# A change to a kernel

A Trainium2 kernel in raw Bass. Each change is traced through the code before it is run; then its result is given, and at the end why.

## The inputs

From the reference program:

~~~python
kernel_name = 'mk_gnn_preln_d2_gnn_r8_703ef8'
~~~

The reference program's inputs, by name, type and shape:

~~~text
x: float32 [6250, 256]
src: int32 [106250]
dst: int32 [106250]
edge_weight: float32 [106250]
L0_gnn_ln6_g: float32 [256]
L0_gnn_ln6_b: float32 [256]
L0_gnn_W6: float32 [256, 256]
L0_gnn_b6: float32 [256]
L0_gnn_ln7_g: float32 [256]
L0_gnn_ln7_b: float32 [256]
L0_gnn_W7: float32 [256, 256]
L0_gnn_b7: float32 [256]
L0_gnn_Wp: float32 [256, 256]
L0_gnn_bp: float32 [256]
L1_gnn_gat_W: float32 [256, 256]
L1_gnn_att_src: float32 [4, 64]
L1_gnn_att_dst: float32 [4, 64]
L1_gnn_gat_bias: float32 [256]
L1_gnn_prelu1_a: float32 [256]
L1_gnn_Wq: float32 [256, 256]
L1_gnn_bq: float32 [256]
L1_gnn_Wk: float32 [256, 256]
L1_gnn_bk: float32 [256]
L1_gnn_Wv: float32 [256, 256]
L1_gnn_bv: float32 [256]
L1_gnn_Wskip: float32 [256, 256]
L1_gnn_bskip: float32 [256]
L1_gnn_prelu2_a: float32 [256]
~~~

## The kernel

This version passes the check below. Parts that the changes do not touch are left out, as marked.

~~~python
from contextlib import ExitStack
import concourse.bass as bass
from concourse import mybir
F32 = mybir.dt.float32
I32 = mybir.dt.int32
ALU = mybir.AluOpType
ACT = mybir.ActivationFunctionType
P = 128
N = 6250
E = 106250
D = 256
H = 4
HC = D // H
U = 8
GE = U * P
NG = -(-E // GE)
NC = NG * U
NT = -(-N // P)
NP = NT * P
NW = NP + P
NB = 8
NBG = 4
ROW = 260
# ... lines 24 to 27 left out
IOA = bass.IndirectOffsetOnAxis
WINDOW_FITS = "a group's windows end less than P nodes after the next group's first node"
class Shared:
    pass
class Tally:
    def __init__(self, eng, sem):
        self.eng, self.sem, self.base, self.k = eng, sem, 0, 0
    def at(self, base):
        self.base, self.k = base, 0
    def chain(self, ins):
        self.k += 1
        ins.then_inc(self.sem, 1)
        self.eng.wait_ge(self.sem, self.base + self.k)
        return ins
def semaphores(nc, c, tag):
    sems = []
    def release():
        nc.clear_and_free_semaphores(sems)
        nc.all_engine_barrier()
    def sem(name):
        sems.append(nc.alloc_semaphore(tag + name))
        return sems[-1]
    c.callback(release)
# ... lines 51 to 59 stand in the diff
    with ExitStack() as c:
        sb = lambda n, s, d=F32: c.enter_context(nc.sbuf_tensor("in_" + n, s, d))
        sem = semaphores(nc, c, "in_")
        pt = c.enter_context(nc.psum_tensor("in_ps", [P, 4, 512], F32))
        dstR, nxtR = sb("dstR", [P, NC], I32), sb("nxtR", [P, NC], I32)
        hiI = sb("hiI", [P, NC], I32)
        rowsI = sb("rowsI", [NG, 3, GE], I32)
        rowsF = sb("rowsF", [NG, 3, GE])
        mks = sb("mks", [NG, 4, GE])
        endI, endF = sb("endI", [1, 2, NC + 1], I32), sb("endF", [1, 2, NC + 1])
        con, sgl, rf = sb("con", [1, NC + 1]), sb("sgl", [1, NC]), sb("rf", [1, NC])
        d0i = sb("d0i", [1, NG + 1], I32)
        d0f = sb("d0f", [1, NG + 1])
        spn = sb("spn", [1, NG], I32)
        rem = sb("rem", [1, NG + 1], I32)
        remf = sb("remf", [1, NG + 1])
        nwf, zero, incl, bas = (sb(n, [1, NG]) for n in ("nwf", "zero", "incl", "bas"))
        gw = sb("gw", [P, 2, D])
        zrow = sb("zrow", [P, D + 1])
        gwT, att, wqT, wkb, bqc = (sb("gwT", [P, 2, D]), sb("att", [P, 2, 2 * H]), sb("wqT", [P, 2, D]),
                                   sb("wkb", [P, 2, D + 1]), sb("bqc", [P, 2]))
        s_set, s_ld, s_w, s_v, s_cast, s_pe, s_st, s_seg, s_rd = (
            sem(n) for n in ("set", "ld", "w", "v", "cast", "pe", "st", "seg", "rd"))
        block = c.enter_context(nc.Block())
        @block.gpsimd
        def _(pool):
            nc.gpsimd.memset(m.ident[:], 0.0).then_inc(s_set, 1)
            nc.gpsimd.memset(m.ones[:], 1.0)
# ... lines 88 to 94 left out
            nc.gpsimd.affine_select(out=m.ident[:], in_=m.ident[:], compare_op=ALU.not_equal, fill=1.0,
                                    base=0, pattern=[[-1, P]], channel_multiplier=1).then_inc(s_set, 1)
        @block.sync
        def _(sp):
            sp.dma_start(dstR[:], a["dst_cols"]).then_inc(s_ld, 16)
            sp.dma_start(nxtR[:], a["next_cols"]).then_inc(s_ld, 16)
            for k in range(3):
                sp.dma_start(rowsI[:, k, :], a["dst_flat"][k:k + NC * P].rearrange("(g e) -> g e", e=GE)).then_inc(s_ld, 16)
            with nc.allow_non_contiguous_dma(reason="first destination of each group"):
                sp.dma_start(d0i[0:1, 0:NG], a["dst_flat"][1:1 + NC * P].rearrange("(a g e) -> a g e", a=1, e=GE)[:, :, 0]).then_inc(s_ld, 16)
# ... lines 105 to 115 left out
            for k, n in enumerate(m.ROWS):
                sp.dma_start(m.rows[:, k, :], a[n].partition_broadcast(P)).then_inc(s_w, 16)
# ... lines 118 to 120 left out
            sp.dma_start(m.ad[NP:NW, :], zrow[:, 0:H]).then_inc(s_st, 16)
            sp.dma_start(m.qk[NP:NW, :], zrow[:]).then_inc(s_st, 16)
            sp.wait_ge(s_seg, 1)
            sp.dma_start(m.masks.rearrange("k (g e) -> g k e", e=GE), mks[:]).then_inc(s_st, 16)
            sp.dma_start(m.dstf.rearrange("(g e) -> g e", e=GE), rowsF[:, 1, :]).then_inc(s_st, 16)
# ... lines 126 to 128 left out
        def _(dve):
# ... lines 130 to 136 left out
            y.chain(nc.vector.scalar_tensor_tensor(m.loF[:], m.hiF[:], -float(P), m.dstF[:], ALU.mult, ALU.add))
# ... lines 138 to 143 left out
            y.chain(nc.vector.tensor_scalar(mks[:], mks[:], -BIG, None, ALU.mult))
# ... lines 145 to 147 left out
            y.chain(nc.vector.tensor_tensor(spn[:], d0i[0:1, 1:NG + 1], d0i[0:1, 0:NG], ALU.subtract))
# ... lines 149 to 152 left out
            y.chain(nc.vector.tensor_scalar(nwf[:], spn[:], 1.0, None, ALU.add))
            y.chain(nc.vector.memset(zero[:], 0.0))
            y.chain(nc.vector.tensor_tensor_scan(incl[:], nwf[:], zero[:], 0.0, ALU.add, ALU.add))
            y.chain(nc.vector.tensor_tensor(bas[:], incl[:], nwf[:], ALU.subtract))
# ... lines 157 to 159 left out
            y.chain(nc.vector.tensor_tensor(con[0:1, 0:NC], endF[0:1, 0, 0:NC], endF[0:1, 1, 0:NC], ALU.is_equal))
            y.chain(nc.vector.tensor_tensor(sgl[:], endF[0:1, 0, 0:NC], endF[0:1, 1, 1:NC + 1], ALU.is_equal))
            y.chain(nc.vector.tensor_scalar(m.cont[:], con[0:1, 0:NC], -1.0, BIG, ALU.add, ALU.mult))
# ... lines 163 to 165 left out
            fv = m.runf[:].rearrange("a (g h v) -> a g h v", h=H, v=U + 1)
            bv = m.runb[:].rearrange("a (g h u) -> a g h u", h=H, u=U)
            y.chain(nc.vector.tensor_tensor(rf[:], con[0:1, 0:NC], sgl[:], ALU.mult))
            y.chain(nc.vector.tensor_scalar(rf[:], rf[:], -1.0, BIG, ALU.add, ALU.mult))
            for h in range(H):
                y.chain(nc.vector.tensor_copy(fv[:, :, h, 1:U + 1], of(rf)))
            y.chain(nc.vector.tensor_tensor(rf[:], con[0:1, 1:NC + 1], sgl[:], ALU.mult))
            y.chain(nc.vector.tensor_scalar(rf[:], rf[:], -1.0, BIG, ALU.add, ALU.mult))
            for h in range(H):
# ... lines 175 to 182 left out
            nc.vector.tensor_scalar(m.rcol[:], pt[:, 1, 0:NG], m.iotap[:, 0:1], None, ALU.is_equal).then_inc(s_rd, 1)
            dve.wait_ge(s_w, 16 * NWL)
            dve.wait_ge(s_pe, 2)
            gv = m.gw[:, :, 0:H * (HC + 1)].rearrange("p k (h c) -> p k h c", h=H)
            for k in range(2):
                nc.vector.tensor_copy(gv[:, k, :, 0:HC], gw[:, k, :].rearrange("p (h c) -> p h c", h=H))
                nc.vector.tensor_copy(gv[:, k, :, HC], pt[:, 0, 16 * k:16 * k + H])
                nc.vector.tensor_copy(m.gw[:, k, H * (HC + 1):AGW], pt[:, 0, 16 * k + H:16 * k + 2 * H])
            dve.wait_ge(s_pe, 3)
            for k in range(2):
                nc.vector.tensor_scalar(m.wqk[:, k, :], pt[:, 2 + k, 0:D + 1], float(D) ** -0.5, None, ALU.mult)
            dve.wait_ge(s_pe, 4)
            y.chain(nc.vector.tensor_scalar(m.bqk[:], pt[0:1, 1, 0:D + 1], float(D) ** -0.5, None, ALU.mult))
        @block.tensor
        def _(pe):
            pe.wait_ge(s_set, 3)
            pe.wait_ge(s_cast, 1)
            nc.tensor.matmul(pt[:, 0, 0:NG], m.ones[0:1, :], d0f[0:1, 0:NG], start=True, stop=True)
            nc.tensor.matmul(pt[:, 1, 0:NG], m.ones[0:1, :], remf[0:1, 0:NG], start=True, stop=True).then_inc(s_pe, 1)
# ... lines 202 to 216 left out
def degrees(nc, m):
    with ExitStack() as c:
        sb = lambda n, s, d=F32: c.enter_context(nc.sbuf_tensor("dg_" + n, s, d))
        sem = semaphores(nc, c, "dg_")
        lo, hi = sb("lo", [P, U, P]), sb("hi", [P, U, NT])
        deg, sd, pos = sb("deg", [P, NT]), sb("sd", [P, NT]), sb("pos", [P, NT])
        zero = sb("zero", [P, P])
        ps = c.enter_context(nc.psum_tensor("dg_ps", [P, 512], F32))
        s_z, s_oh, s_mm, s_v, s_sd = (sem(n) for n in ("z", "oh", "mm", "v", "sd"))
        block = c.enter_context(nc.Block())
        @block.gpsimd
        def _(pool):
            nc.gpsimd.memset(zero[:], 0.0).then_inc(s_z, 1)
        @block.vector
        def _(dve):
            y = Tally(dve, s_v)
            with dve.Fori(0, NG) as g:
                for u in range(U):
                    dve.wait_ge(s_mm, g * U + u + 1)
                    nc.vector.tensor_scalar(lo[:, u, :], m.iota[:], m.loF[:, bass.ds(g * U + u, 1)], None, ALU.is_equal)
                    nc.vector.tensor_scalar(hi[:, u, :], m.iota[:, 0:NT], m.hiF[:, bass.ds(g * U + u, 1)],
                                            m.wF[:, bass.ds(g * U + u, 1)], ALU.is_equal, ALU.mult).then_inc(s_oh, 1)
            dve.wait_ge(s_mm, NC + U + 1)
            y.chain(nc.vector.tensor_scalar(deg[:], ps[:, 0:NT], 1.0, None, ALU.add))
# ... lines 241 to 244 left out
            y.chain(nc.vector.tensor_tensor(m.dis[:], sd[:], pos[:], ALU.mult))
        @block.scalar
        def _(act):
# ... lines 248 to 250 left out
        def _(pe):
            pe.wait_ge(s_z, 1)
            pe.sem_inc(s_mm, U)
            nc.tensor.matmul(ps[:, 0:NT], zero[:], zero[:, 0:NT], start=True, stop=False)
            with pe.Fori(0, NG) as g:
                for u in range(U):
                    pe.wait_ge(s_oh, g * U + u + 1)
                    nc.tensor.matmul(ps[:, 0:NT], lo[:, u, :], hi[:, u, :], start=False, stop=False).then_inc(s_mm, 1)
            nc.tensor.matmul(ps[:, 0:NT], zero[:], zero[:, 0:NT], start=False, stop=True).then_inc(s_mm, 1)
def first_rows(nc, m, x):
    B = 7
    assert NT % B == 0
    with ExitStack() as c:
        sb = lambda n, s, d=F32: c.enter_context(nc.sbuf_tensor("fr_" + n, s, d))
        sem = semaphores(nc, c, "fr_")
        xb, hb, nb = sb("x", [P, B, D]), sb("h", [P, B, D]), sb("n", [P, B, D])
        st, mv, sd, r = sb("st", [P, B, 6]), sb("mv", [P, B, 2]), sb("sd", [P, B]), sb("r", [P, B])
        s_ld, s_v, s_a, s_st, s_go = (sem(n) for n in ("ld", "v", "a", "st", "go"))
# ... lines 269 to 272 left out
        def _(sp):
            with sp.Fori(0, NT // B) as t:
                sp.dma_start(xb[:], rows(x)[:, bass.ds(t * B, B), :]).then_inc(s_ld, 16)
                sp.wait_ge(s_v, t * K + K)
                sp.dma_start(rows(m.h0)[:, bass.ds(t * B, B), :], hb[:]).then_inc(s_st, 16)
                sp.dma_start(rows(m.t1)[:, bass.ds(t * B, B), :], nb[:]).then_inc(s_st, 16)
                sp.wait_ge(s_st, t * 32 + 32)
                hold(m, sp)
        @block.scalar
        def _(act):
            with act.Fori(0, NT // B) as t:
# ... lines 284 to 290 left out
        def _(dve):
            y = Tally(dve, s_v)
            with dve.Fori(0, NT // B) as t:
                y.at(t * K)
                dve.wait_ge(s_ld, t * 16 + 16)
                for part in (0, 1):
# ... lines 297 to 300 left out
                    hold(m, dve)
# ... lines 302 to 306 left out
                    if part == 1:
                        y.chain(nc.vector.tensor_tensor(r[:], r[:], m.dis[:, bass.ds(t * B, B)], ALU.mult))
                    for j in range(B):
                        last = nc.vector.tensor_scalar((hb, nb)[part][:, j, :], src[:, j, :], mv[:, j, 0:1], r[:, j:j + 1],
                                                       ALU.subtract, ALU.mult)
# ... lines 312 to 314 left out
                y.chain(nc.vector.tensor_tensor(nb[:], nb[:], m.row("g6").unsqueeze(1).broadcast_to([P, B, D]), ALU.mult))
                for j in range(B):
                    last = nc.vector.scalar_tensor_tensor(nb[:, j, :], m.row("c6"), m.dis[:, bass.ds(t * B + j, 1)], nb[:, j, :],
                                                          ALU.mult, ALU.add)
# ... lines 319 to 323 left out
def feed_indices(nc, m, sp, g, b, cur, s_cur, s_done):
    sp.wait_ge(s_done, g + 1)
    sp.dma_start(cur[:, b, :], m.srcI[:, bass.ds(g * U, U)]).then_inc(s_cur[b], 16)
def gather_rows(nc, m, pool, cur, G, width, table, s_cur, s_g, nb):
    with pool.Fori(0, NG // nb) as t:
        for b in range(nb):
            pool.wait_ge(s_cur[b], 16 * t + 16)
            hold(m, pool)
# ... lines 332 to 334 left out
def store_windows(nc, m, act, d0, nwin, base, width, ps, stage, s_ohu, s_st, s_ev):
    with act.Fori(0, nwin) as i:
        act.wait_ge(s_ohu, (base + i + 2) * U)
        act.wait_ge(s_st, (base + i) * 16 + 16)
        nc.scalar.activation(stage[:, 0:width], ps[:, 0:width], ACT.Copy).then_inc(s_ev, 1)
        act.wait_ge(s_ev, base + i + 2)
        act.dma_start(m.agg[bass.ds(window_start(nc, d0, i), P), 0:width], stage[:, 0:width]).then_inc(s_st, 16)
def gcn_pass(nc, m, tag, table):
    with ExitStack() as c:
        sb = lambda n, s, d=F32: c.enter_context(nc.sbuf_tensor(tag + n, s, d))
        sem = semaphores(nc, c, tag)
        G, cur = sb("G", [P, NBG, U, D]), sb("cur", [P, NBG, U], I32)
        rel, oh = sb("rel", [P, U]), sb("oh", [P, U, P])
        S, scol, stage = sb("S", [P, P]), sb("scol", [P, 1]), sb("stage", [P, D])
        ps = c.enter_context(nc.psum_tensor(tag + "ps", [P, 512], F32))
        s_cur = [sem(f"cur{b}") for b in range(NBG)]
        s_g = [sem(f"gath{b}") for b in range(NBG)]
        s_zero, s_rel, s_oh, s_ohu, s_S, s_y, s_ev, s_st, s_done = (
            sem(n) for n in ("zero", "rel", "oh", "ohu", "S", "y", "ev", "st", "done"))
        block = c.enter_context(nc.Block())
        @block.sync
        def _(sp):
            with sp.Fori(0, NG // NBG) as t:
                for b in range(NBG):
                    feed_indices(nc, m, sp, t * NBG + b, b, cur, s_cur, s_done)
        @block.gpsimd
        def _(pool):
            nc.gpsimd.memset(S[:], 0.0)
            nc.gpsimd.memset(stage[:], 0.0).then_inc(s_zero, 1)
            gather_rows(nc, m, pool, cur, G, D, table, s_cur, s_g, NBG)
        @block.vector
        def _(dve):
            dve.wait_ge(s_zero, 1)
# ... lines 368 to 374 stand in the diff
                dve.wait_ge(s_y, g + base + 1)
                nc.vector.tensor_copy(scol[:], m.rcol[:, bass.ds(g, 1)]).then_inc(s_y, 1)
                hold(m, dve)
                with dve.Fori(0, nwin) as i:
                    dve.wait_ge(s_rel, g + base + i + 2)
                    for u in range(U):
                        dve.wait_ge(s_ohu, (base + i) * U + u + 1)
                        nc.vector.tensor_scalar(oh[:, u, :], m.iota[:], rel[:, u:u + 1],
                                                m.wF[:, bass.ds(g * U + u, 1)],
                                                ALU.is_equal, ALU.mult).then_inc(s_oh, 1)
                    dve.wait_ge(s_ohu, (base + i + 1) * U)
                    dve.wait_ge(s_y, g + base + i + 2)
                    nc.vector.tensor_copy(S[:, 0:1], scol[:]).then_inc(s_S, 1)
                    dve.wait_ge(s_S, base + i + 1)
                    nc.vector.memset(scol[:], 0.0).then_inc(s_y, 1)
                    dve.wait_ge(s_oh, (base + i + 1) * U)
                    nc.vector.tensor_scalar(rel[:], rel[:], float(P), None, ALU.subtract).then_inc(s_rel, 1)
        @block.tensor
        def _(pe):
# ... lines 394 to 400 stand in the diff
                        pe.wait_ge(s_ev, base + i + 1)
                        for u in range(U):
                            if u == U - 1:
                                pe.wait_ge(s_S, base + i + 1)
                                nc.tensor.matmul(ps[:, 0:D], S[:], stage[:], start=False, stop=False)
                            pe.wait_ge(s_oh, (base + i) * U + u + 1)
                            nc.tensor.matmul(ps[:, 0:D], oh[:, u, :], G[:, b, u, :],
                                             start=(u == 0), stop=(u == U - 1)).then_inc(s_ohu, 1)
        @block.scalar
        def _(act):
            act.sem_inc(s_ev, 1)
# ... lines 412 to 422 stand in the diff
    for k in range(NB):
        body(k, k)
    with eng.Fori(1, NG // NB) as t:
        for b in range(NB):
            body(t * NB + b, b)
    for k in (NG, NG + 1):
        body(k, k % NB)
def softmax_pass(nc, m, tag, table, win_table, gat):
    HH = H if gat else 1
    HU = HH * U
    WW = H if gat else D + 1
    AW = AGW if gat else D + 1
    SW = HC + 1 if gat else D + 1
    MA = 1 if gat else U
    NA = 1 if gat else 4
    KA, KW = (3 if gat else 2), 3
    KC, KX = (4 if gat else 2), 3
    K1, K2, K3 = 2, 10, 2
    with ExitStack() as c:
        sb = lambda n, s, d=F32: c.enter_context(nc.sbuf_tensor(tag + n, s, d))
        sem = semaphores(nc, c, tag)
# ... lines 444 to 450 stand in the diff
        L = sb("L", [P, NB, HH, U])
        Lp, p, z = (sb(n, [P, HH, U]) for n in ("Lp", "p", "z"))
        F, M = sb("F", [HU, P]), sb("M", [HU, 2, P])
        ends = sb("ends", [1, HH, U + 1])
        run = sb("run", [1, HH, U + 1])
        nf, Tf, Tl, Tm = (sb(n, [1, HH, U]) for n in ("nf", "Tf", "Tl", "Tm"))
        dif, fac = sb("dif", [1, HH]), sb("fac", [1, HH])
        junk = sb("junk", [P, D + 1])
        rel, oh = sb("rel", [P, U]), sb("oh", [P, U, P])
        S, scol, stage = sb("S", [P, HH, P]), sb("scol", [P, HH]), sb("stage", [P, AW])
        psA = psb("psA", [P, NA, 512])
# ... lines 462 to 480 stand in the diff
                feed_indices(nc, m, sp, b, b, cur, s_cur, s_done)
            with sp.Fori(0, NG // NB) as t:
# ... lines 483 to 491 stand in the diff
                        sp.dma_start(win[:], win_table[bass.ds(window_start(nc, d0, i), P), 0:WW]).then_inc(s_win, 16)
                    sp.wait_ge(s_s3, g + 1)
                    for h in range(HH):
                        sp.dma_start(mk[h * U:h * U + U, b % 2, :, :],
                                     m.masks[:, bass.ds(g * GE, GE)].rearrange("k (u e) -> u k e", e=P)).then_inc(s_mk[b % 2], 16)
            for b in range(LEAD):
                sp.wait_ge(s_cur[b], 16 * (NG // NB + 1))
        @block.gpsimd
        def _(pool):
            nc.gpsimd.memset(ends[:], -BIG)
            nc.gpsimd.memset(Tl[:], -BIG)
            nc.gpsimd.memset(S[:], 0.0)
            nc.gpsimd.memset(stage[:], 0.0).then_inc(s_zero, 1)
            gather_rows(nc, m, pool, cur, G, ROW, table, s_cur, s_g, NB)
        @block.vector
# ... lines 507 to 519 stand in the diff
                ya.at(g * KA + 4 + n * KW)
                if gat:
                    dve.wait_ge(s_pa, n + 2)
                    ya.chain(nc.vector.tensor_tensor(uh(L[:, b]), uh(L[:, b]), psA[:, 0, 0:HU].rearrange("p (u h) -> p u h", h=H), ALU.add))
                else:
                    for u in range(U):
                        dve.wait_ge(s_pa, n * U + u + 2)
                        if u:
                            dve.wait_ge(s_pu, n * U + u + NA)
                        nc.vector.tensor_tensor_reduce(out=junk[:], in0=G[:, b, u, 0:D + 1], in1=psA[:, u % NA, 0:D + 1],
                                                       scale=1.0, scalar=0.0, op0=ALU.mult, op1=ALU.add,
                                                       accum_out=Lp[:, 0, u:u + 1]).then_inc(s_pu, 1)
                    dve.wait_ge(s_pu, n * U + U + NA)
                    ya.chain(nc.vector.tensor_tensor(L[:, b], L[:, b], Lp[:], ALU.add))
# ... lines 534 to 540 stand in the diff
                        ya.chain(nc.vector.tensor_copy(uh(L[:, b]), heads(G[:, b, :, :])[:, :, :, HC]))
# ... lines 542 to 549 stand in the diff
                    dve.wait_ge(s_fl, g + 1)
                    dve.wait_ge(s_fac, g + 1)
                    first, last = (psX[:, j * HU:j * HU + HU].rearrange("a (h u) -> a h u", h=HH) for j in (0, 1))
                    cont = m.cont[0:1, bass.ds(g * U, U)].unsqueeze(1).broadcast_to([1, HH, U])
                    y2.chain(nc.vector.tensor_copy(ends[:, :, 1:U + 1], last))
                    y2.chain(nc.vector.tensor_tensor_scan(flat(run[:]), m.runf[0:1, bass.ds(g * H * (U + 1), HH * (U + 1))],
                                                          flat(ends[:]), -BIG, ALU.add, ALU.max))
                    y2.chain(nc.vector.tensor_tensor(nf[:], run[:, :, 0:U], cont, ALU.add))
                    y2.chain(nc.vector.tensor_tensor(nf[:], nf[:], first, ALU.max))
                    back = m.runb[0:1, bass.ds(g * H * U, HH * U)]
                    y2.chain(nc.vector.tensor_tensor_scan(flat(Tf[:])[:, ::-1], back, flat(nf[:])[:, ::-1], -BIG, ALU.add, ALU.max))
                    y2.chain(nc.vector.tensor_tensor(Tl[:, :, 0:U - 1], Tf[:, :, 1:U], cont[:, :, 1:U], ALU.add))
                    y2.chain(nc.vector.tensor_tensor(Tm[:], Tl[:], run[:, :, 1:U + 1], ALU.max))
                    y2.chain(nc.vector.tensor_tensor(dif[:], ends[:, :, 0], Tf[:, :, 0], ALU.subtract))
                    y2.chain(nc.vector.tensor_scalar(dif[:], dif[:], 0.0, None, ALU.min))
# ... lines 565 to 573 stand in the diff
                    with dve.If(nwin > 1):
                        with dve.Fori(1, nwin) as i:
                            spread(k, base + i, b)
                            logits(k, base + i, b)
                    ya.at(k * KA + 2 + (base + nwin) * KW)
                    if gat:
# ... lines 580 to 587 stand in the diff
                    dve.wait_ge(s_mk[b % 2], (k - b % 2) * (8 * HH) + 16 * HH)
# ... lines 589 to 607 stand in the diff
                    nc.vector.tensor_copy(pw[:, :, :, HC], uh(p[:]))
# ... lines 609 to 615 stand in the diff
                assert k0 == KC, k0
                if not gat:
                    dve.wait_ge(s_p, g + 1)
                hold(m, dve)
                with dve.Fori(0, nwin) as i:
                    yc.at(g * KC + k0 + (base + i) * KX)
                    for u in range(U):
                        dve.wait_ge(s_ohu, (base + i) * U + u + 1)
                        if gat:
                            nc.vector.tensor_scalar(oh[:, u, :], m.iota[:], rel[:, u:u + 1], None, ALU.is_equal).then_inc(s_oh, 1)
                        else:
                            nc.vector.tensor_scalar(oh[:, u, :], m.iota[:], rel[:, u:u + 1], p[:, 0, u:u + 1],
                                                    ALU.is_equal, ALU.mult).then_inc(s_oh, 1)
                        if u == U - 2:
                            yc.chain(nc.vector.tensor_copy(S[:, :, 0], scol[:]))
                            dve.sem_inc(s_S, 1)
                    yc.chain(nc.vector.memset(scol[:], 0.0))
                    dve.wait_ge(s_oh, (base + i + 1) * U)
                    yc.chain(nc.vector.tensor_scalar(rel[:], rel[:], float(P), None, ALU.subtract))
                    assert yc.k == KX
            skewed(dve, body)
        @block.tensor
# ... lines 638 to 647 stand in the diff
                        for u in range(U):
                            if gat:
                                last = nc.tensor.matmul(psA[:, 0, u * H:u * H + H], ohT[:, u * P:u * P + P], win[:], start=True, stop=True)
                            else:
                                pe.wait_ge(s_pu, (base + i) * U + u + 1)
                                nc.tensor.matmul(psA[:, u % NA, 0:WW], ohT[:, u * P:u * P + P], win[:],
# ... lines 654 to 670 stand in the diff
                    with pe.Fori(0, nwin2) as i:
                        pe.wait_ge(s_ev, base2 + i + 1)
                        for u in range(U):
                            if u == U - 1:
                                pe.wait_ge(s_S, base2 + i + 1)
                                for h in range(HH):
                                    nc.tensor.matmul(ps[:, h * SW:h * SW + SW], S[:, h, :], stage[:, h * SW:h * SW + SW],
                                                     start=False, stop=False)
# ... lines 679 to 695 stand in the diff
            act.sem_inc(s_ev, 1)
            act.sem_inc(s_done, NB)
            act.sem_inc(s_st, 16)
            act.sem_inc(s_fac, 1)
            def body(k, factors=True, sums=True):
                if factors:
# ... lines 702 to 708 stand in the diff
                    act.wait_ge(s_ohu, (base + nwin + 1) * U)
                    act.sem_inc(s_done, 1)
            body(1, sums=False)
# ... lines 712 to 718 stand in the diff
    with ExitStack() as c:
        sb = lambda n, s, d=F32: c.enter_context(nc.sbuf_tensor(tag + n, s, d))
        sem = semaphores(nc, c, tag)
        psb = lambda n, s: c.enter_context(nc.psum_tensor(tag + n, s, F32))
        parts = body(nc, m, sb, sem, psb)
        block = c.enter_context(nc.Block())
        @block.sync
        def _(sp):
            with sp.Fori(0, NT) as t:
                parts["sp"](sp, t)
        @block.scalar
        def _(act):
            with act.Fori(0, NT) as t:
                parts["act"](act, t)
        @block.vector
        def _(dve):
            with dve.Fori(0, NT) as t:
                parts["dve"](dve, t)
        @block.tensor
        def _(pe):
            with pe.Fori(0, NT) as t:
                parts["pe"](pe, t)
def tile(table, t, width=D, at=0):
    return table[bass.ds(t * P, P), at:at + width]
def two_transposes(nc, m, psT, src):
    for k in range(2):
        last = nc.tensor.transpose(psT[:, k * P:k * P + P], src[:, k * P:k * P + P], m.ident[:])
    return last
def products(nc, m, pe, act, t, s, psT, psO, lt, rounds):
    R = len(rounds)
    for j, (src, rhs, n) in enumerate(rounds):
        if pe is not None:
            pe.wait_ge(s.ready, t * R + j + 1)
            for k in range(2):
                last = nc.tensor.transpose(psT[:, k * P:k * P + P], src[:, k * P:k * P + P], m.ident[:])
            last.then_inc(s.turned, 1)
            pe.wait_ge(s.copied, t * R + j + 1)
            for k in range(2):
                last = nc.tensor.matmul(psO[:, 0:n], lt[:, k * P:k * P + P], rhs[:, k, 0:n], start=(k == 0), stop=(k == 1))
            last.then_inc(s.product, 1)
        else:
            act.wait_ge(s.turned, t * R + j + 1)
            nc.scalar.activation(lt[:], psT[:, 0:D], ACT.Copy).then_inc(s.copied, 1)
def gcn_nodes(layer):
    def body(nc, m, sb, sem, psb):
        ag, tt_, res, o1, o2 = (sb(n, [P, D]) for n in ("ag", "tt", "res", "o1", "o2"))
        xin, hb, nb, lt = (sb(n, [P, D]) for n in ("xin", "hb", "nb", "lt"))
        t3 = sb("t3", [P, AGW])
        st, mv, sd, r = sb("st", [P, 6]), sb("mv", [P, 2]), sb("sd", [P, 1]), sb("r", [P, 1])
        psT, psO = psb("psT", [P, 512]), psb("psO", [P, 512])
        s = Shared()
        s.loaded, s.stored, s.chained, s.ready, s.turned = (sem(n) for n in ("loaded", "stored", "chained", "ready", "turned"))
        s.copied, s.product, s.variance, s.deviation, s.result = (
            sem(n) for n in ("copied", "product", "variance", "deviation", "result"))
# ... lines 773 to 776 left out
        R = len(rounds)
        KV = 10
        def sp_part(sp, t):
# ... lines 780 to 783 left out
            if layer == 1:
# ... lines 785 to 787 left out
                hold(m, sp)
            else:
                sp.dma_start(tile(m.xa, t), o2[:]).then_inc(s.stored, 16)
                sp.dma_start(tile(m.t3, t, ROW), t3[:, 0:ROW]).then_inc(s.stored, 16)
                sp.dma_start(tile(m.ad, t, H), t3[:, ROW:AGW]).then_inc(s.stored, 16)
                sp.wait_ge(s.stored, t * 48 + 48)
                hold(m, sp)
        def dve_part(dve, t):
            y = Tally(dve, s.chained)
            y.at(t * KV)
            dve.wait_ge(s.loaded, t * (48 if layer == 1 else 64) + (48 if layer == 1 else 64))
            y.chain(nc.vector.tensor_tensor(ag[:], ag[:], tt_[:], ALU.add))
            dve.sem_inc(s.ready, 1)
            dve.wait_ge(s.product, t * R + 1)
            y.chain(nc.vector.scalar_tensor_tensor(o1[:], psO[:, 0:D], m.dis[:, bass.ds(t, 1)], bias, ALU.mult, ALU.add))
            y.chain(nc.vector.scalar_tensor_tensor(o1[:], o1[:], 0.0, res[:], ALU.max, ALU.add))
            if layer == 2:
                dve.sem_inc(s.ready, 1)
            src = o1
            if layer == 2:
                dve.wait_ge(s.product, t * R + 2)
                y.chain(nc.vector.tensor_tensor(o2[:], psO[:, 0:D], m.row("bp"), ALU.add))
                y.chain(nc.vector.tensor_tensor(o2[:], o2[:], xin[:], ALU.add))
                src = o2
            y.chain(nc.vector.bn_stats(st[:], src[:]))
            hold(m, dve)
            y.chain(nc.vector.bn_aggr(mv[:], st[:]))
            dve.sem_inc(s.variance, 1)
            dve.wait_ge(s.deviation, t + 1)
            y.chain(nc.vector.reciprocal(r[:], sd[:]))
            if layer == 1:
                y.chain(nc.vector.tensor_tensor(r[:], r[:], m.dis[:, bass.ds(t, 1)], ALU.mult))
                y.chain(nc.vector.tensor_scalar(nb[:], o1[:], mv[:, 0:1], r[:, 0:1], ALU.subtract, ALU.mult))
                y.chain(nc.vector.tensor_tensor(nb[:], nb[:], m.row("g7"), ALU.mult))
                y.chain(nc.vector.scalar_tensor_tensor(o2[:], m.row("c7"), m.dis[:, bass.ds(t, 1)], nb[:],
                                                       ALU.mult, ALU.add))
                dve.sem_inc(s.result, 1)
            else:
                y.chain(nc.vector.tensor_scalar(nb[:], o2[:], mv[:, 0:1], r[:, 0:1], ALU.subtract, ALU.mult))
                y.chain(nc.vector.tensor_scalar(hb[:], nb[:], 0.0, None, ALU.max))
                dve.sem_inc(s.ready, 1)
            assert y.k == KV, y.k
        def pe_part(pe, t):
            products(nc, m, pe, None, t, s, psT, psO, lt, rounds)
        def act_part(act, t):
            for j in range(R):
                act.wait_ge(s.turned, t * R + j + 1)
                nc.scalar.activation(lt[:], psT[:, 0:D], ACT.Copy).then_inc(s.copied, 1)
# ... lines 836 to 841 left out
        return dict(sp=sp_part, dve=dve_part, pe=pe_part, act=act_part)
    return body
def gat_nodes(nc, m, sb, sem, psb):
    ag, own, ad = sb("ag", [P, AGW]), sb("own", [P, ROW]), sb("ad", [P, H])
    v, v2 = sb("v", [P, D]), sb("v2", [P, D])
    t4, lt, q = sb("t4", [P, ROW]), sb("lt", [P, D]), sb("q", [P, D + 1])
    mx, ls, m2, ab, sm, rs = (sb(n, [P, H]) for n in ("mx", "ls", "m2", "ab", "sm", "rs"))
    e = sb("e", [P, 2, H])
    psT, psO = psb("psT", [P, 512]), psb("psO", [P, 512])
    s_set, s_loaded, s_stored, s_chained, s_exps, s_exp, s_ready, s_turned, s_copied, s_product, s_q = (
        sem(n) for n in ("set", "loaded", "stored", "chained", "exps", "exp", "ready", "turned", "copied", "product", "q"))
    KV = 20
    hv = lambda t_: t_[:, 0:H * (HC + 1)].rearrange("p (h c) -> p h c", h=H)
    wide = lambda t_: t_[:].rearrange("p (h c) -> p h c", h=H)
    each = lambda t_: t_.unsqueeze(2).broadcast_to([P, H, HC])
    def sp_part(sp, t):
        for to, fr, n in ((ag, m.agg, AGW), (own, m.t3, ROW), (ad, m.ad, H)):
# ... lines 859 to 864 left out
    def dve_part(dve, t):
# ... lines 866 to 876 left out
        dve.sem_inc(s_exps, 1)
# ... lines 878 to 890 left out
        dve.sem_inc(s_ready, 1)
        y.chain(nc.vector.memset(mx[:], 0.0))
        assert y.k == KV, y.k
    def pe_part(pe, t):
# ... lines 895 to 901 left out
        nc.tensor.matmul(psO[:, 0:D + 1], m.ones[0:1, :], m.bqk[:], start=False, stop=True).then_inc(s_product, 1)
    def act_part(act, t):
# ... lines 904 to 906 left out
        nc.scalar.activation(lt[:], psT[:, 0:D], ACT.Copy).then_inc(s_copied, 1)
        act.wait_ge(s_product, t + 1)
        nc.scalar.activation(q[:], psO[:, 0:D + 1], ACT.Copy).then_inc(s_q, 1)
    return dict(sp=sp_part, dve=dve_part, pe=pe_part, act=act_part)
def out_nodes(nc, m, sb, sem, psb):
    ag, t4, xa = sb("ag", [P, D + 1]), sb("t4", [P, ROW]), sb("xa", [P, D])
    an, lt, sa, v, o = sb("an", [P, D + 1]), sb("lt", [P, 4, P]), sb("sa", [1, P]), sb("v", [P, D]), sb("o", [P, D])
    rs = sb("rs", [P, 1])
    psT, psS, psO = psb("psT", [P, 4, P]), psb("psS", [P, 512]), psb("psO", [P, 512])
    s_loaded, s_stored, s_chained, s_ready, s_turned, s_copied, s_product, s_out = (
        sem(n) for n in ("loaded", "stored", "chained", "ready", "turned", "copied", "product", "out"))
# ... lines 918 to 925 left out
    def dve_part(dve, t):
# ... lines 927 to 932 left out
        dve.sem_inc(s_ready, 1)
# ... lines 934 to 937 left out
        dve.sem_inc(s_out, 1)
        assert y.k == KV
    def pe_part(pe, t):
# ... lines 941 to 943 left out
        nc.tensor.transpose(psS[0:1, 0:P], an[:, D:D + 1], m.ident[:]).then_inc(s_turned, 1)
# ... lines 945 to 948 left out
        nc.tensor.matmul(psO[:, 0:D], m.ones[0:1, :], m.bsk[:], start=False, stop=True).then_inc(s_product, 1)
    def act_part(act, t):
        act.wait_ge(s_turned, t + 1)
        nc.scalar.activation(lt[:], psT[:], ACT.Copy).then_inc(s_copied, 1)
        nc.scalar.activation(sa[:], psS[0:1, 0:P], ACT.Copy).then_inc(s_copied, 1)
    return dict(sp=sp_part, dve=dve_part, pe=pe_part, act=act_part)
def build(nc, a, out):
    with ExitStack() as c:
        sb = lambda n, s, d=F32: c.enter_context(nc.sbuf_tensor(n, s, d))
        m = Shared()
        m.ROWS = ("g6", "c6", "b6", "g7", "c7", "b7", "bp", "gat_bias", "prelu1", "prelu2")
        m.ident, m.ones, m.iota = sb("ident", [P, P]), sb("ones", [P, P]), sb("iota", [P, P])
# ... lines 961 to 963 left out
        m.d0rep, m.rcol = sb("d0rep", [P, NG]), sb("rcol", [P, NG])
# ... lines 965 to 978 left out
        m.masks, m.dstf = dram("masks", (4, NC * P)), dram("dstf", (NC * P,))
# ... lines 980 to 1026 left out
~~~

## The check

Each version is built for the chip and then run in the instruction-level simulator with its race detector on. The run must end, and the outputs must be finite and agree with the reference within bounds. A version can fail by a data race, a semaphore race, a deadlock, NaN or inf, wrong values, a read of memory that it has not written, or a refusal by the build. The simulator fills memory that was never written with NaN and refuses most reads of bytes that still belong to an earlier tile. The race detector takes semaphore waits and drains, with what follows from them, as order. Queue order serves between TensorE's matmuls and transposes, except in the row-tile case below; on another engine it does not order a compute instruction's write after an earlier compute instruction's read, whatever the distance. It also counts as data races, when nothing orders them, two engines on one PSUM bank and 32-partition quadrant, reads included; two matmuls from different row tiles of one tiling mode into one bank and quadrant; and two Pool instructions in which different Q7 cores both read or both write the same 16 partitions, the cores being counted from each operand's start partition. A wait on an engine's compute instruction covers its earlier compute instructions. Most reads of SBUF or PSUM bytes last written under another tensor's name are refused, padding included.

## Change 1, to the kernel above

~~~diff
--- before.py
+++ after.py
@@ -51,9 +51,9 @@
     return sem
 def hold(m, eng):
     eng.sem_inc(m.held[str(eng.engine)], 1)
-def load_group(nc, m, eng, g):
+def load_group(nc, m, eng, g, first=False):
     return [eng.value_load(m.ctl[0:1, bass.ds(g * 3 + k, 1)], min_val=lo, max_val=hi)
-            for k, lo, hi in ((0, 0, N - 1), (1, 1, NT), (2, 0, NG + NT))]
+            for k, lo, hi in ((0, 0, N - 1), (1, 1, NT), (2, 0, NG + NT))[not first:]]
 def window_start(nc, d0, i):
     return nc.s_assert_within(d0 + i * P, 0, NP - 1, skip_runtime_bounds_check_because=WINDOW_FITS)
 def load_all(nc, m, a):
@@ -368,7 +368,7 @@
             dve.sem_inc(s_rel, 1)
             dve.sem_inc(s_y, 1)
             with dve.Fori(0, NG) as g:
-                _, nwin, base = load_group(nc, m, dve, g)
+                nwin, base = load_group(nc, m, dve, g)
                 dve.wait_ge(s_rel, g + base + 1)
                 nc.vector.tensor_scalar(rel[:], m.dstF[:, bass.ds(g * U, U)], m.d0rep[:, bass.ds(g, 1)],
                                         None, ALU.subtract).then_inc(s_rel, 1)
@@ -394,7 +394,7 @@
             pe.sem_inc(s_ohu, U)
             with pe.Fori(0, NG // NBG) as t:
                 for b in range(NBG):
-                    _, nwin, base = load_group(nc, m, pe, t * NBG + b)
+                    nwin, base = load_group(nc, m, pe, t * NBG + b)
                     pe.wait_ge(s_g[b], 16 * U * t + 16 * U)
                     hold(m, pe)
                     with pe.Fori(0, nwin) as i:
@@ -412,11 +412,11 @@
             act.sem_inc(s_done, NBG)
             act.sem_inc(s_st, 16)
             with act.Fori(0, NG) as g:
-                d0, nwin, base = load_group(nc, m, act, g)
+                d0, nwin, base = load_group(nc, m, act, g, True)
                 store_windows(nc, m, act, d0, nwin, base, D, ps, stage, s_ohu, s_st, s_ev)
                 act.wait_ge(s_ohu, (base + nwin + 1) * U)
                 act.sem_inc(s_done, 1)
-            _, nwin, base = load_group(nc, m, act, NG - 1)
+            nwin, base = load_group(nc, m, act, NG - 1)
             act.wait_ge(s_st, (base + nwin) * 16 + 16)
             hold(m, act)
 def skewed(eng, body):
@@ -444,7 +444,7 @@
         psb = lambda n, s: c.enter_context(nc.psum_tensor(tag + n, s, F32))
         G, cur = sb("G", [P, NB, U, ROW]), sb("cur", [P, NB, U], I32)
         Gp = sb("Gp", [P, U, AGW])
-        dB, ohT = sb("dB", [P, GE]), sb("ohT", [P, GE])
+        dB, ohT = sb("dB", [P, 2, GE]), sb("ohT", [P, GE])
         win = sb("win", [P, WW])
         wpos = sb("wpos", [P, 1])
         mk = sb("mk", [HU, 2, 4, P])
@@ -462,19 +462,20 @@
         psL, psE, psM, ps = psb("psL", [HU, 512]), psb("psE", [P, 512]), psb("psM", [P, 512]), psb("ps", [P, 512])
         psX = psE[0:1, 0:2 * HU]
         psY = psE[0:HU, 128:130]
-        psF = psM[:, 256:256 + HH]
+        psF = lambda g: psM[:, (g % 2) * 256 + HU:(g % 2) * 256 + HU + HH]
         s_cur = [sem(f"cur{b}") for b in range(NB)]
         s_g = [sem(f"gath{b}") for b in range(NB)]
         s_mk = [sem(f"mk{b}") for b in range(2)]
-        (s_zero, s_db, s_win, s_free, s_ya, s_y1, s_y2, s_y3, s_yc, s_oht, s_pa, s_pu, s_L, s_lt, s_s1, s_fl, s_s2, s_tt,
+        s_db = [sem(f"db{b}") for b in range(2)]
+        (s_zero, s_win, s_free, s_ya, s_y1, s_y2, s_y3, s_yc, s_oht, s_pa, s_pu, s_L, s_lt, s_s1, s_fl, s_s2, s_tt,
          s_s3, s_mb, s_z, s_p, s_fac, s_gp, s_oh, s_ohu, s_S, s_ev, s_st, s_done) = (sem(n) for n in (
-             "zero", "db", "win", "free", "ya", "y1", "y2", "y3", "yc", "oht", "pa", "pu", "L", "lt", "s1", "fl", "s2",
+             "zero", "win", "free", "ya", "y1", "y2", "y3", "yc", "oht", "pa", "pu", "L", "lt", "s1", "fl", "s2",
              "tt", "s3", "mb", "z", "p", "fac", "gp", "oh", "ohu", "S", "ev", "st", "done"))
         block = c.enter_context(nc.Block())
         heads = lambda t_: t_.rearrange("p u (h c) -> p u h c", h=H)
         flat = lambda t_: t_.rearrange("a h u -> a (h u)")
         uh = lambda t_: t_.rearrange("p h u -> p u h")
-        mxs = psM[:, 0:HU].rearrange("p (h u) -> p h u", h=HH)
+        mxs = lambda g: psM[:, (g % 2) * 256:(g % 2) * 256 + HU].rearrange("p (h u) -> p h u", h=HH)
         @block.sync
         def _(sp):
             for b in range(LEAD):
@@ -483,9 +484,9 @@
                 for b in range(NB):
                     g = t * NB + b
                     feed_indices(nc, m, sp, g + LEAD, (b + LEAD) % NB, cur, s_cur, s_done)
-                    d0, nwin, base = load_group(nc, m, sp, g)
+                    d0, nwin, base = load_group(nc, m, sp, g, True)
                     sp.wait_ge(s_free, g + 1)
-                    sp.dma_start(dB[:], m.dstf[bass.ds(g * GE, GE)].partition_broadcast(P)).then_inc(s_db, 16)
+                    sp.dma_start(dB[:, b % 2, :], m.dstf[bass.ds(g * GE, GE)].partition_broadcast(P)).then_inc(s_db[b % 2], 16)
                     with sp.Fori(0, nwin) as i:
                         sp.wait_ge(s_pa, (base + i) * MA + 1)
                         hold(m, sp)
@@ -507,13 +508,14 @@
         def _(dve):
             ya, y1, y2, y3, yc = (Tally(dve, s_) for s_ in (s_ya, s_y1, s_y2, s_y3, s_yc))
             dve.wait_ge(s_zero, 1)
-            dve.sem_inc(s_free, 1)
+            dve.sem_inc(s_free, 2)
             dve.sem_inc(s_pu, NA)
             dve.sem_inc(s_s3, 2)
+            kept = {}
             def spread(g, n, b):
                 ya.at(g * KA + 2 + n * KW)
                 dve.wait_ge(s_pa, n * MA + 1)
-                ya.chain(nc.vector.tensor_scalar(ohT[:], dB[:], wpos[:, 0:1], None, ALU.is_equal))
+                ya.chain(nc.vector.tensor_scalar(ohT[:], dB[:, b % 2, :], wpos[:, 0:1], None, ALU.is_equal))
                 dve.sem_inc(s_oht, 1)
                 ya.chain(nc.vector.tensor_scalar(wpos[:], wpos[:], float(P), None, ALU.add))
             def logits(g, n, b):
@@ -534,7 +536,7 @@
             def body(k, b):
                 fixed = isinstance(k, int)
                 if not fixed or k < NG:
-                    _, nwin, base = load_group(nc, m, dve, k)
+                    nwin, base = kept[b] = load_group(nc, m, dve, k)
                     dve.wait_ge(s_g[b], (k - b) * (16 * U // NB) + 16 * U)
                     ya.at(k * KA + base * KW)
                     if gat:
@@ -542,8 +544,11 @@
                     else:
                         ya.chain(nc.vector.memset(L[:, b], 0.0))
                     ya.chain(nc.vector.tensor_tensor(wpos[:], m.iotap[:], m.d0rep[:, bass.ds(k, 1)], ALU.add))
-                    dve.wait_ge(s_db, k * 16 + 16)
+                    dve.wait_ge(s_db[b % 2], (k - b % 2) * 8 + 16)
                     spread(k, base, b)
+                if not fixed or k >= 2:
+                    dve.wait_ge(s_mb, k - 1)
+                    nc.vector.tensor_tensor(z[:], L[:, (b - 2) % NB], mxs(b), ALU.subtract).then_inc(s_z, 1)
                 if not fixed or 1 <= k <= NG:
                     g = k - 1
                     y2.at(g * K2)
@@ -565,9 +570,6 @@
                     y2.chain(nc.vector.tensor_copy(ends[:, :, 0], run[:, :, U]))
                     dve.sem_inc(s_s2, 1)
                     assert y2.k == K2
-                if not fixed or k >= 2:
-                    dve.wait_ge(s_mb, k - 1)
-                    nc.vector.tensor_tensor(z[:], L[:, (b - 2) % NB], mxs, ALU.subtract).then_inc(s_z, 1)
                 if not fixed or k < NG:
                     logits(k, base, b)
                     hold(m, dve)
@@ -580,8 +582,13 @@
                         ya.chain(nc.vector.scalar_tensor_tensor(L[:, b], L[:, b], 0.2, L[:, b], ALU.mult, ALU.max))
                     dve.sem_inc(s_L, 1)
                     dve.sem_inc(s_free, 1)
-                if not fixed or k >= 2:
-                    weigh(k - 2, (b - 2) % NB)
+                if not fixed or 1 <= k <= NG:
+                    g, q = k - 1, (b - 1) % 2
+                    y3.at(g * K3)
+                    dve.wait_ge(s_tt, g + 1)
+                    for j in (0, 1):
+                        y3.chain(nc.vector.scalar_tensor_tensor(M[:, q, :], mk[:, q, 2 + j, :], psY[:, j:j + 1], M[:, q, :], ALU.add, ALU.max))
+                    dve.sem_inc(s_s3, 1)
                 if not fixed or k < NG:
                     y1.at(k * K1)
                     dve.wait_ge(s_lt, k + 1)
@@ -589,19 +596,14 @@
                     y1.chain(nc.vector.tensor_tensor_scan(F[:], mk[:, b % 2, 0, :], psL[:, 0:P], -BIG, ALU.add, ALU.max))
                     y1.chain(nc.vector.tensor_tensor_scan(M[:, b % 2, ::-1], mk[:, b % 2, 1, ::-1], F[:, ::-1], -BIG, ALU.add, ALU.max))
                     dve.sem_inc(s_s1, 1)
-                if not fixed or 1 <= k <= NG:
-                    g, q = k - 1, (b - 1) % 2
-                    y3.at(g * K3)
-                    dve.wait_ge(s_tt, g + 1)
-                    for j in (0, 1):
-                        y3.chain(nc.vector.scalar_tensor_tensor(M[:, q, :], mk[:, q, 2 + j, :], psY[:, j:j + 1], M[:, q, :], ALU.add, ALU.max))
-                    dve.sem_inc(s_s3, 1)
+                if not fixed or k >= 2:
+                    weigh(k - 2, (b - 2) % NB)
             def weigh(g, b):
-                _, nwin, base = load_group(nc, m, dve, g)
+                nwin, base = kept[b] if b < NB - 2 else load_group(nc, m, dve, g)
                 yc.at(g * KC + base * KX)
                 dve.wait_ge(s_ohu, (base + 1) * U)
                 if gat:
-                    yc.chain(nc.vector.tensor_tensor(Gp[:, :, H * SW:AW], uh(mxs),
+                    yc.chain(nc.vector.tensor_tensor(Gp[:, :, H * SW:AW], uh(mxs(b)),
                                                      m.lastE[:, bass.ds(g * U, U)].unsqueeze(2).broadcast_to([P, U, H]), ALU.mult))
                     dve.wait_ge(s_p, g + 1)
                     pw = heads(Gp[:, :, 0:H * SW])
@@ -609,7 +611,7 @@
                     yc.chain(nc.vector.tensor_tensor(pw[:, :, :, 0:HC], heads(G[:, b, :, :])[:, :, :, 0:HC],
                                                      uh(p[:]).unsqueeze(3).broadcast_to([P, U, H, HC]), ALU.mult))
                     dve.sem_inc(s_gp, 1)
-                yc.chain(nc.vector.tensor_scalar(scol[:], psF, m.rcol[:, bass.ds(g, 1)], None, ALU.mult))
+                yc.chain(nc.vector.tensor_scalar(scol[:], psF(b), m.rcol[:, bass.ds(g, 1)], None, ALU.mult))
                 yc.chain(nc.vector.tensor_scalar(rel[:], m.dstF[:, bass.ds(g * U, U)], m.d0rep[:, bass.ds(g, 1)],
                                                  None, ALU.subtract))
                 k0 = yc.k
@@ -638,10 +640,11 @@
         def _(pe):
             pe.sem_inc(s_pa, 1)
             pe.sem_inc(s_ohu, U)
+            kept = {}
             def body(k, b):
                 fixed = isinstance(k, int)
                 if not fixed or k < NG:
-                    _, nwin, base = load_group(nc, m, pe, k)
+                    nwin, base = kept[b] = load_group(nc, m, pe, k)
                     with pe.Fori(0, nwin) as i:
                         pe.wait_ge(s_win, (base + i) * 16 + 16)
                         pe.wait_ge(s_oht, base + i + 1)
@@ -654,17 +657,30 @@
                                                  start=True, stop=True).then_inc(s_pa, 1)
                         if gat:
                             last.then_inc(s_pa, 1)
-                    pe.wait_ge(s_L, k + 1)
-                    hold(m, pe)
-                    nc.tensor.transpose(psL[:, 0:P], L[:, b].rearrange("p h u -> p (h u)"), m.ident[:]).then_inc(s_lt, 1)
                 if not fixed or 1 <= k <= NG:
                     pe.wait_ge(s_s2, k)
                     hold(m, pe)
                     nc.tensor.matmul(psY[:, 0:1], flat(Tf[:]), m.ones[0:1, 0:1], start=True, stop=True)
                     nc.tensor.matmul(psY[:, 1:2], flat(Tm[:]), m.ones[0:1, 0:1], start=True, stop=True).then_inc(s_tt, 1)
+                if not fixed or k < NG:
+                    pe.wait_ge(s_L, k + 1)
+                    hold(m, pe)
+                    nc.tensor.transpose(psL[:, 0:P], L[:, b].rearrange("p h u -> p (h u)"), m.ident[:]).then_inc(s_lt, 1)
+                if not fixed or 1 <= k <= NG:
+                    pe.wait_ge(s_fac, k + 1)
+                    nc.tensor.matmul(psF(b - 1), m.ones[0:1, :], fac[:], start=True, stop=True)
+                    pe.wait_ge(s_s3, k + 2)
+                    hold(m, pe)
+                    q = (b - 1) % 2
+                    nc.tensor.transpose(psM[:, q * 256:q * 256 + HU], M[:, q, :], m.ident[0:HU, 0:HU]).then_inc(s_mb, 1)
+                if not fixed or k < NG:
+                    pe.wait_ge(s_s1, k + 1)
+                    hold(m, pe)
+                    nc.tensor.matmul(psX[:, 0:HU], M[:, b % 2, 0:1], m.ident[0:HU, 0:HU], start=True, stop=True)
+                    nc.tensor.matmul(psX[:, HU:2 * HU], M[:, b % 2, P - 1:P], m.ident[0:HU, 0:HU], start=True, stop=True).then_inc(s_fl, 1)
                 if not fixed or k >= 2:
                     g, bc = k - 2, (b - 2) % NB
-                    _, nwin2, base2 = load_group(nc, m, pe, g)
+                    nwin2, base2 = kept[bc] if bc < NB - 2 else load_group(nc, m, pe, g)
                     if gat:
                         pe.wait_ge(s_gp, g + 1)
                     hold(m, pe)
@@ -679,17 +695,6 @@
                             pe.wait_ge(s_oh, (base2 + i) * U + u + 1)
                             rhs = Gp[:, u, :] if gat else G[:, bc, u, 0:AW]
                             nc.tensor.matmul(ps[:, 0:AW], oh[:, u, :], rhs, start=(u == 0), stop=(u == U - 1)).then_inc(s_ohu, 1)
-                if not fixed or 1 <= k <= NG:
-                    pe.wait_ge(s_fac, k + 1)
-                    nc.tensor.matmul(psF, m.ones[0:1, :], fac[:], start=True, stop=True)
-                    pe.wait_ge(s_s3, k + 2)
-                    hold(m, pe)
-                    nc.tensor.transpose(psM[:, 0:HU], M[:, (b - 1) % 2, :], m.ident[0:HU, 0:HU]).then_inc(s_mb, 1)
-                if not fixed or k < NG:
-                    pe.wait_ge(s_s1, k + 1)
-                    hold(m, pe)
-                    nc.tensor.matmul(psX[:, 0:HU], M[:, b % 2, 0:1], m.ident[0:HU, 0:HU], start=True, stop=True)
-                    nc.tensor.matmul(psX[:, HU:2 * HU], M[:, b % 2, P - 1:P], m.ident[0:HU, 0:HU], start=True, stop=True).then_inc(s_fl, 1)
             skewed(pe, body)
         @block.scalar
         def _(act):
@@ -702,7 +707,7 @@
                     act.wait_ge(s_s2, k)
                     nc.scalar.activation(fac[:], dif[:], ACT.Exp).then_inc(s_fac, 1)
                 if sums:
-                    d0, nwin, base = load_group(nc, m, act, k - 2)
+                    d0, nwin, base = load_group(nc, m, act, k - 2, True)
                     act.wait_ge(s_z, k - 1)
                     nc.scalar.activation(p[:], z[:], ACT.Exp).then_inc(s_p, 1)
                     store_windows(nc, m, act, d0, nwin, base, AW, ps, stage, s_ohu, s_st, s_ev)
@@ -712,7 +717,7 @@
             with act.Fori(2, NG + 1) as k:
                 body(k)
             body(NG + 1, factors=False)
-            _, nwin, base = load_group(nc, m, act, NG - 1)
+            nwin, base = load_group(nc, m, act, NG - 1)
             act.wait_ge(s_st, (base + nwin) * 16 + 16)
             hold(m, act)
 def node_phase(nc, m, tag, body):
~~~

### Trace

1. The hunks in order.
- `load_group`: gains `first=False`; the slice `[not first:]` drops the `d0` load unless it is asked for.
- `gcn_pass` DVE, PE and ACT: unpack two or three values; no buffer changes.
- `dB` grows to `[P, 2, GE]`.
- `psF` and `mxs` become functions choosing a 256-column half of `psM`; `s_db` becomes two semaphores.
- SP: the `dB` load goes to slot `b % 2`.
- DVE prologue: `s_free` starts at 2; `kept` dict; `spread` reads `dB[:, b % 2, :]`.
- DVE body: the `s_db[b % 2]` wait; the `z` subtraction moves ahead of the y2 block; y3 moves ahead of y1; `weigh` goes last.
- `weigh`: takes `kept[b]` or reloads; reads `mxs(b)` and `psF(b)`.
- PE body: the order becomes windows, `psY`, `psL`, `psF`/`psM`, `psX`, then the sums; formerly the sums stood before `psF`/`psM`.
- ACT: `load_group(..., True)` where `d0` is used.

2. Does the slice return the right values? `not first` is True by default, which indexes as 1, so (nwin, base) come back. With `first=True` it is 0 and all three come back. Each three-name unpack (`d0, nwin, base` in SP, ACT and gcn ACT) passes True, and each two-name unpack does not. These agree.

3. Is `kept` current when read? NG = ceil(106250/1024) = 104 and NB = 8. In the first bodies, k=2..7 reads kept[0..5], filled in the same straight line. In a loop trip, b=2..7 reads kept[0..5], filled earlier in that trip; b=0 and b=1 give slots 6 and 7, for which `load_group` is called. For k=104 and 105, b is 0 and 1, so both are loaded again. No stale value appears.

4. `dB` slots. SP waits `s_free >= g + 1`; DVE starts at 2 and adds one per group. For g=0 and g=1 the waits pass at once. For g=2 a value of 3 is needed, reached after group 0's logits. The reads of `dB` in `spread` go through `ya.chain`, so they have finished before `s_free` is raised. The wait `(k - b % 2) * 8 + 16` gives 16 for k=0 and k=1, 32 for k=2 and k=3, and 416+... for the end: k=103, b=7 gives 102*8+16 = 832 = 52*16, the 52nd load of slot 1. The slot cycle is closed by these counts. `dB` adds 4 KiB a partition; the total cannot be formed with lines left out.

5. Can the new order deadlock? Take body k. DVE's `z` wants `s_mb >= k-1`, which PE gives in body k-1. That PE step wants `s_s3 >= k+1`: 2 plus the y3 count k-1, done in DVE body k-1. It also wants `s_fac >= k`: ACT's initial 1 plus factors 1..k-1. DVE's y2 wants `s_fl >= k`, from PE body k-1. PE `psY` wants `s_s2 >= k`, raised by DVE in body k before logits. The `psL` transpose wants `s_L >= k+1`, after logits, whose `s_pa` comes from the windows first in PE's body. y3 wants `s_tt`, y1 wants `s_lt`, then `weigh` supplies `s_gp`, `s_S` and `s_oh` for PE's last block. ACT's factors for k precede its sums for k-2, whose stores need PE's last block of body k. Nothing in that chain points back to itself.

6. Are `z`, `M` and `mk` safe? `z` is rewritten in body k after `weigh(k-3)` of body k-1 waited `s_p >= k-2`, so ACT's exp of the old `z` is done. `mk` slot g%2 is refilled for g+2 at `s_s3 >= g+3`, after y3 of g. `M[q]` of group k-1 is transposed by PE in body k before `s_s1`-gated work of body k+1; y1 of k+1 writes that slot only after `s_lt >= k+2`, which follows the transpose on PE. These orders hold. `psY` and `psX` in `psE`: `psX` is rewritten after `s_s1 >= k+1`, behind y3's chained read of `psY`; that too is ordered.

7. `psM` is `psb("psM", [P, 512])`, 512 fp32 or 2 KiB a partition: exactly one bank, on all 128 partitions. The two halves are 1 KiB each of the same bank. The Trainium skill's PSUM page states that two engines on one bank and quadrant at once collide, disjoint columns included. So does anything order DVE's reads of one half against PE's writes to the other?

Writers in PE body k: `nc.tensor.matmul(psF(b - 1), ...)` after `s_fac >= k+1`, and `nc.tensor.transpose(psM[:, q * 256:...], ...)` after `s_s3 >= k+2`.
Readers in DVE body k: `z` with `mxs(b)`, then in `weigh` the `Gp` multiply with `uh(mxs(b))` for gat, and `tensor_scalar(scol[:], psF(b), ...)`.

8. The `z` read is early: PE's `psF` matmul comes behind its own `s_L >= k+1` wait, and DVE raises `s_L` after later chained waits, which cover `z`. That pair is ordered.

9. The `weigh` reads, at k=2, b=2, in the gat pass. DVE finishes y3 for group 1 and does `dve.sem_inc(s_s3, 1)`, making 2+2 = 4. PE in body 2 is at `pe.wait_ge(s_s3, k + 2)` = 4, which now passes, and it transposes M[1] into columns 256 to 287 of `psM`. DVE meanwhile runs y1 and enters `weigh(0, 0)`.

What does DVE wait on there? y1 waits `s_lt >= 3`, from the `psL` transpose, which PE issues before `psF`. `weigh` waits `s_ohu >= (base + 1) * U` = 8 with base 0, met by the initial `pe.sem_inc(s_ohu, U)`. It then reads `mxs(0)`, columns 0 to 31. The `s_p >= 1` wait comes after that read and follows only ACT's exp of `z`. None of them follows `s_mb >= 2` or any PE work past `psL`. The wait on `s_mb >= 2` appears only in body 3.

In the other direction, PE's write needs only `s_s3 >= 4`, raised before `weigh`, and `s_fac >= 3`, from ACT after `s_s2 >= 2`. Neither follows a `weigh` read.

10. Did the old order close this? There PE's sums of group k-2 stood before the `psF`/`psM` block, and those sums waited for `s_gp` (gat) or `s_S`/`s_oh`, all raised after DVE had read `psF` and `mxs` in `weigh`. With the sums moved to the end, that order is gone; the halves separate the bytes but not the bank. The lines of `weigh` are all printed, so no hidden wait supplies it. A middle trip, k=50, is the same: PE writes half 1 while `weigh(48)` reads half 0. At k=104, PE still writes group 103's half while DVE reads group 102's. The second softmax pass has the same pair through `psF(b)`.

11. Operands: each PE output stays within one bank, HU=32 plus HH=4 columns fit a 256-column half, and the DVE instructions take one PSUM input each. No refusal is visible there.

12. Weighing: counts, slots and the wait cycle hold. The one fault is DVE's `weigh` reads of `psM` and PE's `psF` matmul and `M` transpose into the same bank and all quadrants, with nothing between them from body 2 of the first softmax pass. It does not depend on values, and the detector counts a shared bank and quadrant as a race. The forecast is a data race by PSUM bank conflict.

Verdict before the run: it fails with a data race (chance of passing: 4 in 100).

### Result

The version failed with a data race.

~~~text
PsumBankConflict: PSUM bank conflict (core 0): DVE READ(g3_psM) and the earlier PE WRITE(g3_psM) both use PSUM bank 3, partitions 0-31, and nothing orders them: the earlier instruction is PE instruction #3541 and engine DVE is only synchronized with PE instructions through #3539.
Prior Instruction I-8320 :  PE Matmult out=[dt.float32@g3_psM_set+256:[[512, 128], [1, 32]]] in=[dt.float32@ident_set:[[128, 32], [1, 32]], dt.float32@g3_M_set+128:[[256, 32], [1, 128]]] start_tensor_calc=True stop_tensor_calc=True is_transpose=True tile_size=(32, 128) tile_position=(0, 0)  update:S[g3_mb]++1
Current Instruction I-4100 : DVE TensorTensor wait:S[g3_ohu]>=R[DVE_tmp_4097] out=[dt.float32@g3_Gp_set+260:[[2112, 128], [264, 8], [1, 4]]] in=[dt.float32@g3_psM_set:[[512, 128], [1, 8], [8, 4]], dt.float32@lastE_set:[[832, 128], [1, 8], [0, 4]]] op=AluOpType.mult  update:S[g3_yc]++1
~~~

## Trying a fix

Step 9 found it: Matmult I-8320 is the transpose of `M[1]` into `g3_psM+256`, and I-4100 is `weigh`'s `Gp` multiply reading `mxs`. DVE is synchronized only through PE #3539, short of #3541. PE must wait until both `weigh` reads end, yet still precede the sums.

~~~diff
--- before.py
+++ after.py
@@ -468,4 +468,5 @@
         s_mk = [sem(f"mk{b}") for b in range(2)]
         s_db = [sem(f"db{b}") for b in range(2)]
+        s_mr = sem("mr")
         (s_zero, s_win, s_free, s_ya, s_y1, s_y2, s_y3, s_yc, s_oht, s_pa, s_pu, s_L, s_lt, s_s1, s_fl, s_s2, s_tt,
          s_s3, s_mb, s_z, s_p, s_fac, s_gp, s_oh, s_ohu, s_S, s_ev, s_st, s_done) = (sem(n) for n in (
@@ -613,4 +614,5 @@
                     dve.sem_inc(s_gp, 1)
                 yc.chain(nc.vector.tensor_scalar(scol[:], psF(b), m.rcol[:, bass.ds(g, 1)], None, ALU.mult))
+                dve.sem_inc(s_mr, 1)
                 yc.chain(nc.vector.tensor_scalar(rel[:], m.dstF[:, bass.ds(g * U, U)], m.d0rep[:, bass.ds(g, 1)],
                                                  None, ALU.subtract))
@@ -669,4 +671,6 @@
                 if not fixed or 1 <= k <= NG:
                     pe.wait_ge(s_fac, k + 1)
+                    if not fixed or k >= 2:
+                        pe.wait_ge(s_mr, k - 1)
                     nc.tensor.matmul(psF(b - 1), m.ones[0:1, :], fac[:], start=True, stop=True)
                     pe.wait_ge(s_s3, k + 2)
~~~

`weigh(k - 2)` raises `s_mr` to k-1 after its chained `mxs` and `psF` reads, and PE body k waits for that before either write. The reads need only earlier sums, ACT's exp, `s_tt` and `s_lt`, all supplied before this wait, so no cycle appears. The later `z` read still follows `s_mb`. One semaphore is added and no bank. What remains is a second fault hidden behind the first, such as one resting on left-out lines. Chance of passing: 86 in 100.

The patched version passed the check.

The pass confirms that the wait on `s_mr` closes the race and does not deadlock; the patched version was not run on a chip. It cures the fault. It gives up running PE's `psF` and `M` writes during y1 and the start of `weigh`. The `psX` matmuls behind them, which wait for y1 through `s_s1` in any case, can no longer run during the start of `weigh` either. "The reads need only earlier sums" is false: DVE also passes `s_mk`, `s_fl` and `s_fac` waits before them.

## Why change 1 failed

The deciding rule goes by bank and quadrant, not address: the Trainium skill's PSUM page gives it, and the check applies it.

In the passing kernel, `weigh` stood before y3, so `s_s3` followed its reads of `psM`. PE's sums, waiting on `s_S` and `s_oh`, also stood before the `psF` matmul.

On trn2 an actual overlap raises `PSUM_COLLISION` and mostly corrupts the read, so the outputs can be wrong on a chip; the version was not run there.

The trace in hindsight. The forecast was right. Step 9 decided it and names the reported pair exactly; step 7 supplies the one-bank fact.

Step 4's "416+... for the end" is false: the final value is 832, as the same sentence then computes. Step 10's "all raised after DVE had read `psF` and `mxs`" is false for `s_gp`, raised before the `scol` read of `psF`; `s_S` and `s_oh` protected that read. Step 8's "behind its own `s_L >= k+1` wait" fails at k=104, where that block is skipped; `s_s2 >= k` orders it.

The message confirms the transpose against the `mxs` read; the `psF` pairs and the second softmax pass were not reported. The patched version keeps the new order and slots and adds one wait, which supports steps 3 to 6.

To carry over. When a PSUM tile is split into halves so that one engine may write while another reads, check that the halves lie in different 2 KiB banks, or that the two accesses touch different 32-partition quadrants; otherwise order the accesses by a wait. When a consumer block is moved past a semaphore increment, list which writes that increment used to hold back.
